# A change to a kernel

A Trainium2 kernel in Tile for eight cores. Each change is traced through the code before it is run; then its result is given, and at the end why.

## The inputs

From the reference program:

~~~python
kernel_name = 'mk_prb_d1_jaxref_r4_2d4126'
~~~

The reference program's inputs, by name, type and shape, before any split over the cores:

~~~text
L0_attn_x: bfloat16 [8, 512, 256]
L0_attn_W_q: bfloat16 [256, 256]
L0_attn_b_q: bfloat16 [256]
L0_attn_W_k: bfloat16 [256, 256]
L0_attn_b_k: bfloat16 [256]
L0_attn_W_v: bfloat16 [256, 256]
L0_attn_b_v: bfloat16 [256]
L0_attn_W_o: bfloat16 [256, 256]
L0_attn_b_o: bfloat16 [256]
L0_attn_rel_k_table: bfloat16 [5, 16]
L0_attn_rel_v_table: bfloat16 [5, 16]
L0_ffn_W_r: bfloat16 [256, 256]
L0_ffn_W_k: bfloat16 [256, 256]
L0_ffn_W_v: bfloat16 [256, 256]
L0_ffn_mu_r: bfloat16 [256]
L0_ffn_mu_k: bfloat16 [256]
~~~

## The kernel

This version passes the check below.

~~~python
import math
import ml_dtypes
import numpy as np
import concourse.replica_groups as rg
from concourse import bass, mybir
from concourse.libnrt import PhysicalAddress
ET = mybir.EngineType
AF = mybir.ActivationFunctionType
ALU = mybir.AluOpType
BF = mybir.dt.bfloat16
F32 = mybir.dt.float32
NCORES = 8
NJ = 4
LIMIT = 41472.0
ORDER = """
warm bn0 ag0 mab sq0 bn1 rc0 ag1 xn0 sq1 tbl bcol rc1 tr0 xn1 eT0 tr1 ebc bn2 K0 eT1 ag2 Q0 bn3 vb K1 eK0 qA0
V0 ag3 eK1 qB0 Q1 rs2 eV0 D1 SC0 SC1 eQ1 E0 misc rvd xn3 D0 xn2 qf0 qA1 E1 tr2 emisc qB1 wtv xb3 R SC2 pdA1
eT2 xb2 SC3 E2 pdA0 Q2 M1 ewv ma0 dgA E3 eQ2 wtr M2 SC4 ewr peA K2 sQ0 E4 qA2 SC5 xb1 eK2 wtk pem E5 M0 V2 qB2
pdB0 SC6 ewk mm0 SC7 xd E6 AV0 AV1 pdB1 sk1 xmr1 E7 md0 SC8 xmr0 dgB E8 M4 SC9 M7 nr0 xmk0 rr00 rr01 E9 nm0
SC10 M5 M6 eV2 AV4 E10 AV5 AV2 xmk1 rr10 M9 rr11 sk0 gR peB SC11 sQ1 th0 ma1 kk10 th1 kk11 mm1 SC12 E11 ek1
gmm kk00 E12 M8 SC13 M3 gr1 ma2 kk01 E13 ma3 gtr SC14 ek0 M12 AV3 E14 md1 SC15 mm3 gr2 kv1 E15 SC16 nr1 M13
eF1 mm2 kv0 E16 nm1 ot0 SC17 eF0 xb0 AV8 E17 AV9 ifV AV10 eO0 M16 AV7 pz0 AV11 pj0 AV6 M17 yo0 md2 SC18 X0 nr2
SC19 nm2 E18 ot1 pz1 ot2 eO1 AV13 AV17 E19 eO2 AV18 pj1 pz2 pj2 yo1 AV14 yo2 AV15 X1 AV12 md30 X2 md31 AV19
nr30 AV16 nm30 nr31 ot30 pz3 nm31 eO30 ot31 pj30 eO31 pj31 yo3 X3
"""
NC_ = 128 + 8 + 2 + 2
def input_shard_spec():
    return {"L0_attn_x": (("core_a", "core_b", "hbm"), None, None)}
def _consts():
    c = np.zeros((128, NC_), np.float32)
    p = np.arange(128)
    c[p, p] = 1.0
    c[p, 128 + p // 16] = 1.0
    c[:, 136] = (p // 16) % 2 == 0
    c[:, 137] = (p // 16) % 2 == 1
    c[0, 138:140] = -1.0
    c[1, 138] = 1.0
    c[2, 139] = 1.0
    return c.astype(ml_dtypes.bfloat16)
def _mask():
    m = (np.arange(128) // 16) % 2 == 0
    return np.repeat(m[:, None], 512, axis=1).astype(ml_dtypes.bfloat16)
def _addr(arm, rank):
    base = arm.logical - arm.logical % NCORES
    return PhysicalAddress.from_phys(rg.logical_to_physical_core_id(base + rank, trn_type="TRN2"))
def kernel(tc, ins, outs):
    nc = tc.nc
    x, out = ins["L0_attn_x"], outs[0]
    W = {k: ins["L0_attn_W_" + k] for k in "qkvo"}
    B = {k: ins["L0_attn_b_" + k] for k in "qkvo"}
    FW = {k: ins["L0_ffn_W_" + k] for k in "rkv"}
    mu = {k: ins["L0_ffn_mu_" + k] for k in "rk"}
    rk, rv = ins["L0_attn_rel_k_table"], ins["L0_attn_rel_v_table"]
    cdram = nc.inline_tensor(_consts(), name="kconsts")
    mdram = nc.inline_tensor(_mask(), name="kmask")
    V, S, G, T = nc.vector, nc.scalar, nc.gpsimd, nc.tensor
    with (
        tc.sbuf_pool(name="sb", bufs=1) as sb,
        tc.psum_pool(name="pss", bufs=2) as pss,
        tc.psum_pool(name="pso", bufs=1) as pso,
        tc.psum_pool(name="psm", bufs=3) as psm,
        tc.manual_schedule(),
    ):
        def tl(shape, name, dt=BF):
            return sb.tile(shape, dt, name=name)
        def pm(shape, name, dt=F32):
            return psm.tile(shape, dt, name=name, tag="m")
        every = [tl([128, NCORES, 256], f"every{j}") for j in range(NJ)]
        Y = [tl([128, 256], f"y{j}") for j in range(NJ)]
        X = tl([128, 4, 256], "X")
        cst = tl([128, NC_], "cst")
        rows = tl([1, 2, 256], "rows")
        bvb, bob, rvb = tl([128, 256], "bvb"), tl([128, 256], "bob"), tl([128, 48], "rvb")
        rkrep = tl([5, 8, 16], "rkrep")
        w = {k: tl([128, 2, 256], "w" + k) for k in "qkvo"}
        fw = {k: tl([128, 2, 256], "fw" + k) for k in "rkv"}
        ident, b8, D = cst[:, 0:128], cst[:, 128:136], cst[0:5, 138:140]
        xv = x[0].rearrange("(j p) c -> p j c", p=128)
        def ld(e, t, src):
            e.dma_start(out=t, in_=src)
        def wsrc(a):
            return a[:, :].rearrange("(a p) d -> p a d", p=128)
        def row(e, i, src):
            ld(e, rows[:, i], src[:].unsqueeze(0))
        ones = tl([128, 512], "ones")
        bq = tl([128, 2, 128], "bq")
        V.memset(bq[:], 0.0)
        maskA = tl([128, 2, 256], "maskA")
        S.preload_act_table_set("sqrt_and_others")
        ld(nc.sync, X[:, 0], xv[:, 0])
        ld(nc.scalar, cst[:], cdram[:, :])
        ld(nc.sync, X[:, 1], xv[:, 1])
        ld(nc.sync, w["k"][:], wsrc(W["k"]))
        ld(nc.sync, w["q"][:], wsrc(W["q"]))
        ld(nc.sync, X[:, 2:4], xv[:, 2:4])
        ld(G, bq[0:1].rearrange("p a b -> p (a b)"), B["q"][:].unsqueeze(0))
        ld(nc.sync, w["v"][:], wsrc(W["v"]))
        ld(nc.sync, maskA[:].rearrange("p a b -> p (a b)"), mdram[:, :])
        ld(nc.sync, bvb[:], B["v"][:].unsqueeze(0).to_broadcast([128, 256]))
        ld(nc.sync, rvb[:], rv[0:3, :].rearrange("r d -> (r d)").unsqueeze(0).to_broadcast([128, 48]))
        ld(nc.sync, rkrep[:], rk[:, :].unsqueeze(1).to_broadcast([5, 8, 16]))
        row(nc.sync, 0, mu["r"])
        row(nc.sync, 1, mu["k"])
        ld(nc.sync, fw["r"][:], wsrc(FW["r"]))
        ld(nc.sync, fw["k"][:], wsrc(FW["k"]))
        ld(nc.sync, bob[:], B["o"][:].unsqueeze(0).to_broadcast([128, 256]))
        ld(nc.sync, fw["v"][:], wsrc(FW["v"]))
        wov = W["o"][:, :].rearrange("(t g r) d -> t r g d", t=2, g=2)
        for t in range(2):
            ld(nc.sync, w["o"][64 * t : 64 * t + 64], wov[t])
        with tc.collective(
            replica_groups=[list(range(NCORES))], shared_outs=[e[:] for e in every], sems=NJ
        ) as cc:
            xnT = tl([128, 2, 514], "xnT")
            KT = tl([128, 2, 514], "KT")
            QAB = tl([128, 2, 2, 512], "QAB")
            VV = tl([128, 4, 2, 16, 17], "VV")
            eps = tl([128, 1], "eps", F32)
            vb = tl([128, 16, 16], "vb")
            nhalf = tl([128, 2], "nhalf", F32)
            okm = tl([128, 2, 128], "okm", mybir.dt.uint16)
            rvd = tl([128, 2, 17], "rvd")
            OT = tl([128, 4, 2, 128], "OT")
            warm = tl([128, 512], "warm")
            V.memset(warm[:], 0.0)
            V.memset(ones[:], 1.0)
            V.memset(eps[:], 1e-5)
            G.memset(nhalf[:], -0.5)
            G.memset(xnT[:, :, 0:2], 0.0)
            G.memset(KT[:, :, 0:2], 0.0)
            G.memset(VV[:, :, 1, :, 16:17], 1.0)
            G.memset(VV[0:1, 0, 0], 0.0)
            G.memset(rvd[:, :, 16:17], 0.0)
            G.memset(okm[:], 1)
            G.memset(OT[:], 0.0)
            def warmup(n):
                ps = pss.tile([128, 2, 512], F32, name="pswarm", tag="s")
                for i in range(n):
                    T.matmul(ps[:, i % 2], lhsT=warm[:, 0:128], rhs=warm[:], start=True, stop=True, skip_group_check=True)
            st = tl([128, 4, 6], "st", F32)
            mv = tl([128, 4, 2], "mv", F32)
            ve = tl([128, 4], "ve", F32)
            rstd = tl([128, 4], "rstd", F32)
            nmr = tl([128, 4], "nmr", F32)
            xn = tl([128, 4, 256], "xn")
            def stats(j):
                V.bn_stats(st[:, j], X[:, j])
                V.bn_aggr(mv[:, j], st[:, j])
            def rs(j0, n):
                s = slice(j0, j0 + n)
                G.tensor_scalar(ve[:, s], mv[:, s, 1], 1e-5, None, ALU.add)
                G.tensor_tensor(rstd[:, s], ve[:, s], nhalf[:, 0:n], ALU.pow)
            def rs_act(j):
                S.activation(ve[:, j : j + 1], mv[:, j, 1:2], AF.Sqrt, bias=eps[:])
            def xnorm(j):
                V.tensor_scalar(xn[:, j], X[:, j], mv[:, j, 0:1], rstd[:, j : j + 1], ALU.subtract, ALU.mult)
            def xnorm_act(j):
                G.tensor_scalar(nmr[:, j : j + 1], mv[:, j, 0:1], rstd[:, j : j + 1], -1.0, ALU.mult, ALU.mult)
                S.activation(xn[:, j], X[:, j], AF.Identity, bias=nmr[:, j : j + 1], scale=rstd[:, j : j + 1])
            psT_ = {}
            def tr(j0, n):
                ps = psT_[j0] = pm([128, 2, n * 128], "psT", BF)
                for j in range(j0, j0 + n):
                    for c in range(2):
                        T.transpose(
                            ps[:, c, 128 * (j - j0) : 128 * (j - j0) + 128], xn[:, j, 128 * c : 128 * c + 128], ident
                        )
            def eT(j0, n):
                V.tensor_copy(xnT[:, :, 2 + 128 * j0 : 2 + 128 * (j0 + n)], psT_[j0][:])
            mAB = tl([128, 2], "mAB", F32)
            def qk_mm(nm, j0, n):
                biased = nm == "q" and j0 == 0
                qk_tile(nm, j0, n)
                ps = ps_[nm, j0]
                for t in range(2):
                    if biased:
                        T.matmul(
                            ps[:, t], lhsT=bq[:, t], rhs=ones[:, 0 : 128 * n], start=(t == 0), stop=False,
                            skip_group_check=True,
                        )
                    for c in range(2):
                        T.matmul(
                            ps[:, t], lhsT=w[nm][:, c, 128 * t : 128 * t + 128],
                            rhs=xnT[:, c, 2 + 128 * j0 : 2 + 128 * (j0 + n)],
                            start=(not biased and c == 0 and t == 0), stop=(c == 1), skip_group_check=True,
                        )
            bcol = tl([128, 2], "bcol", F32)
            def bcol_pe():
                ps = ps_["bcol"] = pm([128, 2], "psbc")
                for t in range(2):
                    T.matmul(
                        ps[:, t : t + 1], lhsT=bq[:, t], rhs=ones[:, 0:1], start=(t == 0), stop=True, skip_group_check=True
                    )
            def e_bcol():
                V.tensor_copy(bcol[:], ps_["bcol"][:])
            Qf = tl([128, 2, 512], "Qf")
            ps_ = {}
            def qk_tile(nm, j0, n):
                if j0 == 0:
                    if "qk0" not in ps_:
                        ps_["qk0"] = pss.tile([128, 2, 512], F32, name="psqk0", tag="s")
                    ps_[nm, j0] = ps_["qk0"][:, "kq".index(nm), 0:256].rearrange("p (a b) -> p a b", a=2)
                else:
                    ps_[nm, j0] = pm([128, 2, 128 * n], "ps" + nm)[:]
            def qk_pe(nm, j0, n):
                qk_mm(nm, j0, n)
            def ev_k(j0, n):
                s = slice(2 + 128 * j0, 2 + 128 * (j0 + n))
                V.tensor_copy(KT[:, :, s], ps_["k", j0])
            def ev_q(j0, n):
                s = slice(128 * j0, 128 * (j0 + n))
                V.tensor_tensor(
                    Qf[:, :, s], ps_["q", j0], bcol[:].unsqueeze(2).to_broadcast([128, 2, 128 * n]), ALU.add
                )
            def q_a(j0, n):
                s = slice(128 * j0, 128 * (j0 + n))
                V.tensor_tensor(QAB[:, 0, :, s], Qf[:, :, s], maskA[:, :, 0 : 128 * n], ALU.mult)
            def q_b(j0, n):
                s = slice(128 * j0, 128 * (j0 + n))
                V.tensor_tensor(QAB[:, 1, :, s], Qf[:, :, s], QAB[:, 0, :, s], ALU.subtract)
            U = [(0, 0, 0), (0, 0, 1)]
            U += [(1, 1, 0), (1, 1, 1), (0, 1, 0), (0, 1, 1)]
            U += [(k, 2, t) for k in (2, 1, 0) for t in range(2)]
            U += [(k, 3, t) for t in range(2) for k in (3, 2, 0, 1)]
            PT = {u: tl([128, 8, 128], f"PT{u[0]}{u[1]}{u[2]}") for u in U}
            pst_ = {}
            def score(u):
                k, j, gp = u
                ps = pss.tile([128, 2, 2, 256], F32, name="pssc", tag="s")
                for t in range(2):
                    for b in range(2):
                        r = 64 * gp + 32 * b
                        T.matmul(
                            ps[:, b, t],
                            lhsT=KT[r : r + 32, t, 2 + 128 * k : 130 + 128 * k],
                            rhs=QAB[r : r + 32, :, t, 128 * j : 128 * j + 128],
                            start=True, stop=True, skip_group_check=True,
                        )
                pst_[u] = ps
            def expu(u):
                k, j, gp = u
                S.activation(
                    PT[u][:].rearrange("p h q -> p (h q)"), pst_[u][:].rearrange("p b t x -> p (b t x)"), AF.Exp, scale=0.25
                )
            def maskp(u):
                k, j, gp = u
                if k == j:
                    G.affine_select(
                        PT[u][:], PT[u][:], [[0, 8], [1, 128]], ALU.is_ge, 0.0, base=-2, channel_multiplier=-1
                    )
                elif k == j - 1:
                    a = PT[u][96:128, :, 0:1]
                    G.affine_select(a, a, [[0, 8], [0, 1]], ALU.is_ge, 0.0, base=30, channel_multiplier=-1)
            po = {}
            def av(u):
                k, j, gp = u
                first = j not in po
                if first:
                    po[j] = pso.tile([128, 272], F32, name="po", tag="o")
                for t in range(2):
                    for b in range(2):
                        for e in range(2):
                            h = 8 * gp + 4 * t + 2 * b + e
                            T.matmul(
                                po[j][:, 17 * h : 17 * h + 17], lhsT=PT[u][:, 4 * b + 2 * t + e],
                                rhs=VV[:, k, 1, h], start=(first and t + b + e == 0), stop=False,
                                skip_group_check=True,
                            )
            def av_md(j, gp=None):
                hs = slice(0, 16) if gp is None else slice(8 * gp, 8 * gp + 8)
                for m in range(2):
                    T.matmul(
                        po[j][:, 17 * hs.start : 17 * hs.stop], lhsT=ident,
                        rhs=md[:, j, m, hs].rearrange("p h d -> p (h d)"),
                        start=False, stop=(m == 1), skip_group_check=True,
                    )
            def hperm(a):
                return a.rearrange("p (t g r) -> p g t r", t=2, g=2)
            def vproj(jp):
                ps = ps_["v", jp] = pm([128, 2, 256], "psv")
                for jj in range(2):
                    j = 2 * jp + jj
                    for c in range(2):
                        T.matmul(
                            ps[:, jj], lhsT=xnT[:, c, 2 + 128 * j : 130 + 128 * j], rhs=hperm(w["v"][:, c]),
                            start=(c == 0), stop=(c == 1),
                        )
            def eV(jp):
                ps = ps_["v", jp]
                V.tensor_tensor(
                    VV[:, 2 * jp : 2 * jp + 2, 1, :, 0:16], ps[:].rearrange("p j (h d) -> p j h d", d=16),
                    vb[:].unsqueeze(1).to_broadcast([128, 2, 16, 16]), ALU.add,
                )
                j0 = 2 * jp
                nc.sync.dma_start(out=VV[1:128, j0 : j0 + 2, 0], in_=VV[0:127, j0 : j0 + 2, 1])
                lo = max(j0, 1)
                nc.sync.dma_start(out=VV[0:1, lo : j0 + 2, 0], in_=VV[127:128, lo - 1 : j0 + 1, 1])
            rd = tl([128, 6], "rd", F32)
            R = tl([128, 2, 8], "R")
            def misc_b():
                ps = ps_["misc"] = pm([128, 8], "psmisc")
                T.matmul(ps[:, 0:2], lhsT=rkrep[:].rearrange("r h d -> r (h d)"), rhs=D, start=True, stop=True)
                for wi in range(2):
                    for c in range(2):
                        T.matmul(
                            ps[:, 2 + 2 * wi + c : 3 + 2 * wi + c], lhsT=rows[:, wi, 128 * c : 128 * c + 128],
                            rhs=ones[0:1, 0:1], start=True, stop=True,
                        )
            def e_misc():
                V.tensor_copy(rd[:], ps_["misc"][:, 0:6])
            def mk_R():
                for m in range(2):
                    V.tensor_scalar(R[:, m], b8, rd[:, m : m + 1], None, ALU.mult)
            pd = tl([128, 2, 2, 512], "pd")
            pe = tl([128, 4, 2, 16], "pe")
            md = tl([128, 4, 2, 16, 17], "md")
            def pdm(hf, m):
                s = slice(256 * hf, 256 * hf + 256)
                V.tensor_tensor(
                    pd[:, m, :, s], Qf[:, :, s], KT[:, :, 1 + m + 256 * hf : 257 + m + 256 * hf], ALU.mult
                )
            def diag_j(ps, s, first=True):
                for t in range(2):
                    o = ps.rearrange("p m (g t r) -> p t m g r", g=2, t=2)[:, t]
                    T.matmul(
                        o, lhsT=Qf[:, t, s], rhs=R[:].rearrange("p m (g r) -> p m g r", g=2), start=(first and t == 0), stop=False,
                        skip_group_check=True,
                    )
                    for m in range(2):
                        T.matmul(o[:, m], lhsT=pd[:, m, t, s], rhs=b8, start=False, stop=True, skip_group_check=True)
            def diag_pe(hf):
                ps = ps_["pst", hf] = pm([128, 2, 2, 16], "pst")
                for jj in range(2):
                    j = 2 * hf + jj
                    diag_j(ps[:, jj], slice(128 * j, 128 * j + 128), jj == 0)
            def pexp(hf):
                S.activation(pe[:, 2 * hf : 2 * hf + 2], ps_["pst", hf][:], AF.Exp, scale=0.25)
            def md_add(j):
                V.tensor_tensor(md[:, j], VV[:, j], rvd[:].unsqueeze(2).to_broadcast([128, 2, 16, 17]), ALU.add)
            def md_mul(j):
                G.tensor_tensor(md[:, j], md[:, j], pe[:, j].unsqueeze(3).to_broadcast([128, 2, 16, 17]), ALU.mult)
            rl = tl([128, 4, 16], "rl", F32)
            On = tl([128, 4, 16, 16], "On")
            def pov(j):
                return po[j][:].rearrange("p (h d) -> p h d", d=17)
            def nrec(j, hs):
                V.reciprocal(rl[:, j, hs], pov(j)[:, hs, 16])
            def nmul(j, hs):
                V.tensor_tensor(
                    On[:, j, hs], pov(j)[:, hs, 0:16],
                    rl[:, j, hs].unsqueeze(2).to_broadcast([128, hs.stop - hs.start, 16]), ALU.mult,
                )
            def ot(j, cs):
                ps = ps_["ot", j, cs[0]] = pm([128, len(cs), 128], "pot", BF)
                for i, c in enumerate(cs):
                    T.transpose(ps[:, i], On[:, j, 8 * c : 8 * c + 8, :].rearrange("p h d -> p (h d)"), ident)
            def eO(j, cs):
                n = len(cs)
                V.copy_predicated(OT[:, j, cs[0] : cs[0] + n], okm[:, 0:n], ps_["ot", j, cs[0]][:])
            py = {}
            xb = tl([128, 4, 256], "xb")
            def xbias(j):
                G.tensor_tensor(xb[:, j], X[:, j], bob[:], ALU.add)
            def proj0(j):
                py[j] = pm([128, 256], "py")
                T.matmul(py[j][:], lhsT=ident, rhs=xb[:, j], start=True, stop=False)
            def proj(j, cs):
                for c in cs:
                    T.matmul(py[j][:], lhsT=OT[:, j, c], rhs=w["o"][:, c], start=False, stop=(c == 1))
            def yout(j):
                V.tensor_tensor(Y[j][:], py[j][:], F[:, j], ALU.add)
            ov = out[:, :, :].rearrange("b (j p) c -> j p b c", p=128)
            def exchange(j):
                for arm in tc.SwitchCoreId(engines=[ET.Pool, ET.SP], n=128):
                    rank = arm.logical % NCORES
                    root = _addr(arm, 0)
                    if rank != 0:
                        mask = rg.get_dma_mask_from_physical(arm.pa.phys, root.phys)
                        cc.remote_dma(
                            every[j][:, rank, :], Y[j][:], remote_sem=cc.sems[j],
                            pid=root.pnc, routing_id=root.rid, dma_engine_mask=mask,
                        )
                    else:
                        if j == 0:
                            cc.wait_entry_barrier(synchronizes=[])
                        n = 0
                        for r in range(1, NCORES):
                            src = _addr(arm, r)
                            n += bin(rg.get_dma_mask_from_physical(src.phys, arm.pa.phys)).count("1")
                        nc.sync.dma_start(out=ov[j][:, 0], in_=Y[j][:])
                        cc.wait_inc(cc.sems[j], n, acquire=[every[j][:]])
                        nc.sync.dma_start(out=ov[j][:, 1:8], in_=every[j][:, 1:8])
            wT = tl([128, 2, 2, 256], "wT")
            xd = tl([128, 2, 512], "xd")
            xm = tl([128, 2, 2, 512], "xm")
            wvT = tl([128, 2, 256], "wvT")
            th = tl([128, 4, 256], "th")
            ka = tl([128, 2, 512], "ka")
            kr = tl([128, 2, 512], "kr")
            F = tl([128, 4, 256], "F")
            def wtr(nm):
                ps = ps_["w", nm] = pm([128, 2, 256], "pswt", BF)
                for a in range(2):
                    for c in range(2):
                        T.transpose(ps[:, c, 128 * a : 128 * a + 128], fw[nm][:, a, 128 * c : 128 * c + 128], ident)
            def e_wv():
                V.tensor_scalar(wvT[:], ps_["w", "v"][:], 0.5, None, ALU.mult)
            def e_w(nm):
                V.tensor_copy(wT[:, "rk".index(nm)], ps_["w", nm][:])
            def xdiff():
                V.tensor_tensor(xd[:], xnT[:, :, 2:514], xnT[:, :, 1:513], ALU.subtract)
            def xmix(nm, c):
                wi = "rk".index(nm)
                V.scalar_tensor_tensor(
                    xm[:, wi, c], xd[:, c], rd[:, 2 + 2 * wi + c : 3 + 2 * wi + c], xnT[:, c, 1:513], ALU.mult, ALU.add
                )
            def ffn_r(jp, jj):
                if jj == 0:
                    ps_["r", jp] = pm([128, 2, 256], "psr")
                s = slice(256 * jp + 128 * jj, 256 * jp + 128 * jj + 128)
                for c in range(2):
                    T.matmul(ps_["r", jp][:, jj], lhsT=xm[:, 0, c, s], rhs=wT[:, 0, c], start=(c == 0), stop=(c == 1))
            def th_(jp):
                S.activation(th[:, 2 * jp : 2 * jp + 2], ps_["r", jp][:], AF.Tanh, scale=0.5)
            def ffn_k(dch, c):
                if c == 0:
                    ps_["kk", dch] = pm([128, 512], "psk")
                T.matmul(
                    ps_["kk", dch][:], lhsT=wT[:, 1, c, 128 * dch : 128 * dch + 128], rhs=xm[:, 1, c],
                    start=(c == 0), stop=(c == 1),
                )
            def e_k(dch):
                ps = ps_["kk", dch][:]
                V.tensor_scalar(kr[:, dch], ps, 0.0, None, ALU.max)
                V.tensor_tensor(ka[:, dch], kr[:, dch], kr[:, dch], ALU.mult)
            def ffn_v(jp):
                ps = ps_["kv", jp] = pm([128, 2, 256], "pskv")
                for jj in range(2):
                    j = 2 * jp + jj
                    for dch in range(2):
                        T.matmul(
                            ps[:, jj], lhsT=ka[:, dch, 128 * j : 128 * j + 128], rhs=wvT[:, dch],
                            start=(dch == 0), stop=(dch == 1),
                        )
            def eF(jp):
                V.scalar_tensor_tensor(
                    F[:, 2 * jp : 2 * jp + 2], th[:, 2 * jp : 2 * jp + 2], 1.0, ps_["kv", jp][:], ALU.add, ALU.mult
                )
            def vbias():
                for t in range(2):
                    G.tensor_tensor(
                        vb[:].rearrange("p (g t r) d -> p g t r d", g=2, t=2)[:, :, t],
                        bvb[:].rearrange("p (t g r d) -> p t g r d", t=2, g=2, d=16)[:, t],
                        rvb[:, 0:16].unsqueeze(1).unsqueeze(1).to_broadcast([128, 2, 4, 16]), ALU.add,
                    )
            def rvdiff():
                G.tensor_tensor(
                    rvd[:, :, 0:16], rvb[:, 16:48].rearrange("p (m d) -> p m d", m=2),
                    rvb[:, 0:16].unsqueeze(1).to_broadcast([128, 2, 16]), ALU.subtract,
                )
            def qf0():
                G.tensor_tensor(Qf[:, :, 0:128], QAB[:, 0, :, 0:128], QAB[:, 1, :, 0:128], ALU.add)
            sqk = tl([128, 2, 2, 512], "sqk")
            R2 = tl([128, 16], "R2")
            red = tl([128, 3], "red")
            m3 = tl([1, 3], "m3", F32)
            bound = tl([1, 1], "bound", F32)
            safe = tl([1, 1], "safe", mybir.dt.int32)
            def sq_k(t):
                G.tensor_tensor(sqk[:, 1, t], KT[:, t, 2:514], KT[:, t, 2:514], ALU.mult)
            def sq_q(t):
                V.tensor_tensor(sqk[:, 0, t], Qf[:, t], Qf[:, t], ALU.mult)
            def g_rel():
                r = R[:].rearrange("p m h -> p (m h)")
                V.tensor_tensor(R2[:], r, r, ALU.mult)
            def g_norms():
                ps = ps_["gn"] = pm([128, 3, 4, 16], "psgn")
                T.matmul(
                    ps[:, 2], lhsT=ones[:, 0:128], rhs=R2[:].unsqueeze(1).to_broadcast([128, 4, 16]),
                    start=True, stop=True, skip_group_check=True,
                )
                for i in range(2):
                    for t in range(2):
                        for j in range(4):
                            T.matmul(
                                ps[:, i, j, 8 * t : 8 * t + 8], lhsT=sqk[:, i, t, 128 * j : 128 * j + 128], rhs=b8,
                                start=False, stop=True, skip_group_check=True,
                            )
            def g_max():
                V.tensor_reduce(red[:], ps_["gn"][:].rearrange("p a j h -> p a (j h)"), mybir.AxisListType.X, ALU.max)
            scr_ = {}
            def g_tr():
                scr_["t"] = pm([128, 512], "psgt")
                ps = ps_["gt"] = scr_["t"][0:1, 0:384].rearrange("p (a k) -> p a k", a=3)
                for i in range(3):
                    T.matmul(
                        ps[:, i], lhsT=red[:, i : i + 1], rhs=ident, start=(i == 0), stop=True, skip_group_check=True
                    )
            def g_flag():
                V.tensor_reduce(m3[:], ps_["gt"], mybir.AxisListType.X, ALU.max)
                V.scalar_tensor_tensor(bound[:], m3[:, 1:2], m3[:, 2:3], m3[:, 0:1], ALU.add, ALU.mult)
                V.tensor_scalar(safe[:], bound[:], LIMIT, None, ALU.is_le)
            def slow_path():
                dsc, Z, ebase = tl([128, 2, 16], "dsc", F32), tl([128, 514], "Z", F32), tl([128, 514], "ebase", F32)
                mx, ls, P = tl([128, 1], "mx", F32), tl([128, 1], "ls", F32), tl([128, 512], "Pslow")
                PTs, dv, o1 = tl([128, 4, 128], "PTs"), tl([128, 2, 16], "dv", F32), tl([128, 16], "o1", F32)
                o2, b8f, qm = tl([128, 16, 16], "o2"), tl([128, 8], "b8f", F32), tl([128, 128], "qm")
                vj, nm = tl([128, 2, 16, 17], "vj"), tl([128, 896], "nmask", F32)
                scr = scr_["t"]
                G.memset(ebase[:], math.e)
                G.memset(nm[:], 0.0)
                G.affine_select(nm[:], nm[:], [[-1, 896]], ALU.is_ge, -1e30, base=382, channel_multiplier=1)
                G.tensor_copy(b8f[:], b8)
                with tc.For_i(0, 4, 1, hint_engines=(), name="slowj") as j:
                    s = bass.ds(j * 128, 128)
                    ps = scr[:, 0:32].rearrange("p (m h) -> p m h", m=2)
                    diag_j(ps, s)
                    V.tensor_copy(dsc[:], ps)
                    V.tensor_copy(vj[:], VV[:, bass.ds(j, 1)].rearrange("p j m h d -> p (j m) h d"))
                    with tc.If(j == 0):
                        V.memset(dsc[0:1, 0], -1e30)
                    V.tensor_tensor(
                        vj[:, :, :, 0:16], vj[:, :, :, 0:16],
                        rvd[:, :, 0:16].unsqueeze(2).to_broadcast([128, 2, 16, 16]), ALU.add,
                    )
                    with tc.For_i(0, 4, 1, hint_engines=(), name="slowh") as r2:
                        for g in range(2):
                            for t in range(2):
                                h0 = 8 * g + 4 * t
                                hd = bass.ds(r2 + h0, 1)
                                V.tensor_scalar(qm[:], Qf[:, t, s], b8f[:, bass.ds(r2 + 4 * g, 1)], None, ALU.mult)
                                T.matmul(scr[:], lhsT=qm[:], rhs=KT[:, t, 2:514], start=True, stop=True)
                                V.scalar_tensor_tensor(
                                    Z[:, 0:512], scr[:], 0.25, nm[:, bass.ds(384 - j * 128, 512)], ALU.mult, ALU.add
                                )
                                V.tensor_scalar(
                                    Z[:, 512:514], dsc[:, :, hd].rearrange("p m h -> p (m h)"), 0.25, None, ALU.mult
                                )
                                V.tensor_reduce(mx[:], Z[:], mybir.AxisListType.X, ALU.max)
                                V.tensor_scalar(Z[:], Z[:], mx[:], None, ALU.subtract)
                                G.tensor_tensor(Z[:], ebase[:], Z[:], ALU.pow)
                                V.tensor_reduce(ls[:], Z[:], mybir.AxisListType.X, ALU.add)
                                V.reciprocal(ls[:], ls[:])
                                V.tensor_scalar(Z[:], Z[:], ls[:], None, ALU.mult)
                                V.tensor_copy(P[:], Z[:, 0:512])
                                for k in range(4):
                                    ks = slice(128 * k, 128 * k + 128)
                                    T.matmul(
                                        scr[:, ks], lhsT=P[:, ks], rhs=ident, start=(k == 0), stop=True,
                                        skip_group_check=True,
                                    )
                                V.tensor_copy(PTs[:].rearrange("p k q -> p (k q)"), scr[:])
                                pa = scr[:, 0:16]
                                for k in range(4):
                                    T.matmul(
                                        pa, lhsT=PTs[:, k],
                                        rhs=VV[:, k, 1, hd, 0:16].rearrange("p h d -> p (h d)"), start=(k == 0), stop=(k == 3),
                                    )
                                V.tensor_copy(dv[:], vj[:, :, hd, 0:16].rearrange("p m h d -> p m (h d)"))
                                V.scalar_tensor_tensor(o1[:], dv[:, 0], Z[:, 512:513], pa, ALU.mult, ALU.add)
                                V.scalar_tensor_tensor(
                                    o2[:, hd].rearrange("p h d -> p (h d)"), dv[:, 1], Z[:, 513:514], o1[:], ALU.mult, ALU.add
                                )
                    for c in range(2):
                        T.matmul(
                            scr[:, 128 * c : 128 * c + 128], lhsT=o2[:, 8 * c : 8 * c + 8].rearrange("p h d -> p (h d)"),
                            rhs=ident, start=(c == 0), stop=True, skip_group_check=True,
                        )
                    V.tensor_copy(OT[:, bass.ds(j, 1)].rearrange("p j c q -> p (j c q)"), scr[:, 0:256])
                G.memset(okm[:], 0)
            def guard():
                r = nc.values_load(
                    safe[:], min_val=0, max_val=1, skip_runtime_bounds_check_because="a comparison writes it: 0 or 1",
                )
                with tc.If(r != 1, preferred_fallthrough_block=True, name="slow"):
                    slow_path()
            def dummy(n):
                ps = pm([128, 512], "psdum")
                for i in range(n):
                    T.matmul(ps[:], lhsT=warm[:, 0:128], rhs=warm[:], start=True, stop=True, skip_group_check=True)
            allh = slice(0, 16)
            hh = (slice(0, 8), slice(8, 16))
            def qmask0(e):
                def f():
                    S.activation(QAB[:, e, :, 0:128], ps_["q", 0], AF.Copy, scale=mAB[:, e : e + 1])
                return f
            ops = {
                "warm": lambda: warmup(7),
                "mab": lambda: V.tensor_copy(mAB[:], cst[:, 136:138]),
                "tbl": lambda: S.preload_act_table_set("exp_and_others"),
                "bcol": bcol_pe, "ebc": e_bcol, "rs2": lambda: rs(2, 2),
                "vb": vbias, "rvd": rvdiff, "misc": misc_b, "emisc": e_misc, "R": mk_R, "qf0": qf0,
                "dgA": lambda: diag_pe(0), "dgB": lambda: diag_pe(1), "peA": lambda: pexp(0), "peB": lambda: pexp(1),
                "pem": lambda: G.memset(pe[0:1, 0, 0], 0.0),
                "wtr": lambda: wtr("r"), "wtk": lambda: wtr("k"), "wtv": lambda: wtr("v"), "ewv": e_wv,
                "ewr": lambda: e_w("r"), "ewk": lambda: e_w("k"), "xd": xdiff,
                "qA0": qmask0(0), "qB0": qmask0(1),
                "qA1": lambda: q_a(1, 1), "qB1": lambda: q_b(1, 1), "qA2": lambda: q_a(2, 2), "qB2": lambda: q_b(2, 2),
            }
            def add(name, fn, *a):
                ops[name] = lambda: fn(*a)
            for j in range(4):
                add(f"bn{j}", V.bn_stats, st[:, j], X[:, j])
                add(f"ag{j}", V.bn_aggr, mv[:, j], st[:, j])
                add(f"xn{j}", xnorm, j)
                add(f"ma{j}", md_add, j)
                add(f"mm{j}", md_mul, j)
                add(f"pz{j}", proj0, j)
                add(f"xb{j}", xbias, j)
                add(f"yo{j}", yout, j)
                add(f"X{j}", exchange, j)
            for j in range(3):
                add(f"md{j}", av_md, j)
                add(f"nr{j}", nrec, j, allh)
                add(f"nm{j}", nmul, j, allh)
                add(f"ot{j}", ot, j, [0, 1])
                add(f"eO{j}", eO, j, [0, 1])
                add(f"pj{j}", proj, j, [0, 1])
            for g in range(2):
                add(f"md3{g}", av_md, 3, g)
                add(f"nr3{g}", nrec, 3, hh[g])
                add(f"nm3{g}", nmul, 3, hh[g])
                add(f"ot3{g}", ot, 3, [g])
                add(f"eO3{g}", eO, 3, [g])
                add(f"pj3{g}", proj, 3, [g])
                add(f"sq{g}", rs_act, g)
                add(f"rc{g}", V.reciprocal, rstd[:, g : g + 1], ve[:, g : g + 1])
                add(f"xmr{g}", xmix, "r", g)
                add(f"xmk{g}", xmix, "k", g)
                add(f"V{2 * g}", vproj, g)
                add(f"eV{2 * g}", eV, g)
                add(f"pdA{g}", pdm, 0, g)
                add(f"pdB{g}", pdm, 1, g)
                for h in range(2):
                    add(f"kk{g}{h}", ffn_k, g, h)
                    add(f"rr{g}{h}", ffn_r, g, h)
                add(f"ek{g}", e_k, g)
                add(f"th{g}", th_, g)
                add(f"kv{g}", ffn_v, g)
                add(f"eF{g}", eF, g)
            for i, (j, n) in enumerate([(0, 1), (1, 1), (2, 2)]):
                add(f"tr{i}", tr, j, n)
                add(f"eT{i}", eT, j, n)
                for c in "kq":
                    add(f"{c.upper()}{i}", qk_pe, c, j, n)
                add(f"eK{i}", ev_k, j, n)
                add(f"eQ{i}", ev_q, j, n)
            for i, u in enumerate(U):
                add(f"SC{i}", score, u)
                add(f"E{i}", expu, u)
                add(f"M{i}", maskp, u)
                add(f"AV{i}", av, u)
            for t in range(2):
                add(f"sk{t}", sq_k, t)
                add(f"sQ{t}", sq_q, t)
            ops.update(gR=g_rel, gmm=g_norms, gr1=g_max, gtr=g_tr, gr2=g_flag, ifV=guard)
            for i in range(10):
                add(f"D{i}", dummy, 1)
            for name in ORDER.split():
                ops[name]()
~~~

## The check

Each version is built for the chip and then run in the instruction-level simulator with its race detector on. The run must end, and the outputs must be finite and agree with the reference within bounds. A version can fail by a data race, a semaphore race, a deadlock, NaN or inf, wrong values, a read of memory that it has not written, or a refusal by the build. The simulator fills memory that was never written with NaN and refuses most reads of bytes that still belong to an earlier tile. Tile gives a tile its slot at its first write; tiles of one tag take their slots in the order in which the code first writes them, while other ready work may be reordered; a deadlock over slots is found when the kernel is built. The race detector takes semaphore waits and drains, with what follows from them, as order. Queue order serves between TensorE's matmuls and transposes, except in the row-tile case below; on another engine it does not order a compute instruction's write after an earlier compute instruction's read, whatever the distance. It also counts as data races, when nothing orders them, two engines on one PSUM bank and 32-partition quadrant, reads included; two matmuls from different row tiles of one tiling mode into one bank and quadrant; and two Pool instructions in which different Q7 cores both read or both write the same 16 partitions, the cores being counted from each operand's start partition. A wait on an engine's compute instruction covers its earlier compute instructions. Most reads of SBUF or PSUM bytes last written under another tensor's name are refused, padding included.

## Change 1, to the kernel above

~~~diff
--- before.py
+++ after.py
@@ -13,15 +13,15 @@
 NJ = 4
 LIMIT = 41472.0
 ORDER = """
-warm bn0 ag0 mab sq0 bn1 rc0 ag1 xn0 sq1 tbl bcol rc1 tr0 xn1 eT0 tr1 ebc bn2 K0 eT1 ag2 Q0 bn3 vb K1 eK0 qA0
-V0 ag3 eK1 qB0 Q1 rs2 eV0 D1 SC0 SC1 eQ1 E0 misc rvd xn3 D0 xn2 qf0 qA1 E1 tr2 emisc qB1 wtv xb3 R SC2 pdA1
-eT2 xb2 SC3 E2 pdA0 Q2 M1 ewv ma0 dgA E3 eQ2 wtr M2 SC4 ewr peA K2 sQ0 E4 qA2 SC5 xb1 eK2 wtk pem E5 M0 V2 qB2
-pdB0 SC6 ewk mm0 SC7 xd E6 AV0 AV1 pdB1 sk1 xmr1 E7 md0 SC8 xmr0 dgB E8 M4 SC9 M7 nr0 xmk0 rr00 rr01 E9 nm0
-SC10 M5 M6 eV2 AV4 E10 AV5 AV2 xmk1 rr10 M9 rr11 sk0 gR peB SC11 sQ1 th0 ma1 kk10 th1 kk11 mm1 SC12 E11 ek1
-gmm kk00 E12 M8 SC13 M3 gr1 ma2 kk01 E13 ma3 gtr SC14 ek0 M12 AV3 E14 md1 SC15 mm3 gr2 kv1 E15 SC16 nr1 M13
-eF1 mm2 kv0 E16 nm1 ot0 SC17 eF0 xb0 AV8 E17 AV9 ifV AV10 eO0 M16 AV7 pz0 AV11 pj0 AV6 M17 yo0 md2 SC18 X0 nr2
-SC19 nm2 E18 ot1 pz1 ot2 eO1 AV13 AV17 E19 eO2 AV18 pj1 pz2 pj2 yo1 AV14 yo2 AV15 X1 AV12 md30 X2 md31 AV19
-nr30 AV16 nm30 nr31 ot30 pz3 nm31 eO30 ot31 pj30 eO31 pj31 yo3 X3
+warm bn0 ag0 mab sq0 bn1 rc0 ag1 xn0 sq1 tbl bcol rc1 tr0 xn1 ebc eT0 tr1 bn3 K0 eT1 ag3 Q0 bn2 vb K1 eK0 qA0
+V0 ag2 eK1 qB0 Q1 rs2 eV0 D3 SC0 SC1 eQ1 E0 misc rvd xn3 D1 qA1 D2 qf0 emisc xn2 E1 D0 R tr2 xb3 qB1 wtv pdA1
+SC2 eT2 xb1 ewv SC3 E2 Q2 pdA0 M1 gR ma0 wtr dgA E3 eQ2 M0 SC4 ewr K2 peA qA2 E4 xd pem M3 SC5 V2 eK2 E5 AV0
+mm0 qB2 AV1 wtk xmr0 SC6 M5 SC7 xmr1 M4 E6 md0 sk0 pdB0 rr00 nr0 E7 rr01 eV2 SC8 M6 pdB1 rr10 th0 nm0 SC9 sQ1
+sk1 E8 AV4 sQ0 AV3 rr11 ewk AV5 E9 xmk0 SC10 M8 xb0 gmm ma1 th1 M2 xmk1 D5 E10 SC11 gr1 dgB ma2 mm1 gtr E11
+ma3 AV2 kk00 gr2 SC12 M7 peB SC13 E12 md1 kk10 mm2 nr1 kk01 nm1 E13 kk11 SC14 ek0 AV8 mm3 AV6 E14 AV10 AV11
+ifV ek1 AV7 ot1 M13 ot0 M12 SC15 SC16 eO1 E15 kv1 eO0 M9 xb2 kv0 eF1 E16 AV9 md2 eF0 pz0 pj0 M16 nr2 SC17 yo0
+SC18 nm2 E17 pz1 pj1 X0 ot2 pz2 yo1 AV13 E18 AV14 eO2 M17 SC19 X1 AV12 E19 AV15 pj2 md30 AV17 yo2 md31 AV18
+nr30 X2 AV19 nm30 AV16 D7 nr31 ot30 nm31 eO30 ot31 D8 eO31 pz3 pj30 pj31 D4 yo3 D6 X3
 """
 NC_ = 128 + 8 + 2 + 2
 def input_shard_spec():
@@ -196,10 +196,8 @@
             Qf = tl([128, 2, 512], "Qf")
             ps_ = {}
             def qk_tile(nm, j0, n):
-                if j0 == 0:
-                    if "qk0" not in ps_:
-                        ps_["qk0"] = pss.tile([128, 2, 512], F32, name="psqk0", tag="s")
-                    ps_[nm, j0] = ps_["qk0"][:, "kq".index(nm), 0:256].rearrange("p (a b) -> p a b", a=2)
+                if j0 == 0 and nm == "q":
+                    ps_[nm, j0] = pss.tile([128, 2, 128], F32, name="psq0", tag="s")[:]
                 else:
                     ps_[nm, j0] = pm([128, 2, 128 * n], "ps" + nm)[:]
             def qk_pe(nm, j0, n):
@@ -252,25 +250,33 @@
                     a = PT[u][96:128, :, 0:1]
                     G.affine_select(a, a, [[0, 8], [0, 1]], ALU.is_ge, 0.0, base=30, channel_multiplier=-1)
             po = {}
+            def po_key(j, g):
+                return (3, g) if j == 3 else j
             def av(u):
                 k, j, gp = u
-                first = j not in po
+                first = po_key(j, gp) not in po
                 if first:
-                    po[j] = pso.tile([128, 272], F32, name="po", tag="o")
+                    if (j, gp) == (3, 1):
+                        po[3, 1] = pm([128, 136], "po3")
+                    else:
+                        po[po_key(j, gp)] = pso.tile([128, 272], F32, name="po", tag="o")
+                p = po[po_key(j, gp)]
                 for t in range(2):
                     for b in range(2):
                         for e in range(2):
-                            h = 8 * gp + 4 * t + 2 * b + e
+                            h = 4 * t + 2 * b + e
+                            c = 17 * (h if j == 3 else 8 * gp + h)
                             T.matmul(
-                                po[j][:, 17 * h : 17 * h + 17], lhsT=PT[u][:, 4 * b + 2 * t + e],
-                                rhs=VV[:, k, 1, h], start=(first and t + b + e == 0), stop=False,
+                                p[:, c : c + 17], lhsT=PT[u][:, 4 * b + 2 * t + e],
+                                rhs=VV[:, k, 1, 8 * gp + h], start=(first and t + b + e == 0), stop=False,
                                 skip_group_check=True,
                             )
             def av_md(j, gp=None):
                 hs = slice(0, 16) if gp is None else slice(8 * gp, 8 * gp + 8)
+                p = po[po_key(j, gp)]
                 for m in range(2):
                     T.matmul(
-                        po[j][:, 17 * hs.start : 17 * hs.stop], lhsT=ident,
+                        p[:, 0 : 17 * (hs.stop - hs.start)], lhsT=ident,
                         rhs=md[:, j, m, hs].rearrange("p h d -> p (h d)"),
                         start=False, stop=(m == 1), skip_group_check=True,
                     )
@@ -341,13 +347,14 @@
                 G.tensor_tensor(md[:, j], md[:, j], pe[:, j].unsqueeze(3).to_broadcast([128, 2, 16, 17]), ALU.mult)
             rl = tl([128, 4, 16], "rl", F32)
             On = tl([128, 4, 16, 16], "On")
-            def pov(j):
-                return po[j][:].rearrange("p (h d) -> p h d", d=17)
+            def pov(j, hs):
+                n = hs.stop - hs.start
+                return po[po_key(j, hs.start // 8)][:, 0 : 17 * n].rearrange("p (h d) -> p h d", d=17)
             def nrec(j, hs):
-                V.reciprocal(rl[:, j, hs], pov(j)[:, hs, 16])
+                V.reciprocal(rl[:, j, hs], pov(j, hs)[:, :, 16])
             def nmul(j, hs):
                 V.tensor_tensor(
-                    On[:, j, hs], pov(j)[:, hs, 0:16],
+                    On[:, j, hs], pov(j, hs)[:, :, 0:16],
                     rl[:, j, hs].unsqueeze(2).to_broadcast([128, hs.stop - hs.start, 16]), ALU.mult,
                 )
             def ot(j, cs):
~~~

### Trace

1. Hunks in order.
 - ORDER: the whole issue order is replaced. Dummies D0 to D8 (D9 excepted) are spread through it and touch tag "m". AV, M, X, gate and FFN steps move.
 - `qk_tile`: the shared "psqk0" tile goes. K0 takes a tag "m" tile; Q0 takes a [128,2,128] F32 tile "psq0" of tag "s".
 - `po_key`, `av`, `av_md`: query block 3 gets two accumulators, (3,0) in `pso` and (3,1) as `pm([128, 136], "po3")`. Column offsets change.
 - `pov`, `nrec`, `nmul`: they read through the new key, with heads rebased to 0.

2. Are all operations still present, with no name unknown? The list holds E0-E19, SC0-SC19, AV0-AV19 (order 0,1,4,3,5,2,8,6,10,11,7,9,13,14,12,15,17,18,19,16), and M0-M9, 12, 13, 16, 17. Every masked unit (k==j or k==j-1) therefore keeps its mask. `for i in range(10)` defines every D used. No operation is lost.

3. Q0 in "psq0". The tile holds 2*128 fp32 = 1 KiB, inside one bank. For t=0 the bias matmul has `start=(t == 0)`, which clears the bank's bits. The two weight matmuls accumulate. For t=1 the bias matmul has start False onto clear bits, so it overwrites, as the Trainium skill's PSUM page states. All 256 columns are written before `qmask0` reads them. K0 has `start=(not biased and c == 0 and t == 0)`; t=1, c=0 overwrites and c=1 adds. Both views have shape [128,2,128], which suits `ev_k` and the QAB slice.

4. Tag "s", two slots: warm, psq0, SC0, SC1 and so on. SC1 needs qA0 and qB0, both listed earlier. SC2 needs E0, SC3 E1, SC4 E2, SC8 E6, SC12 E10, SC16 E14, SC19 E17; each precedes. The intermediate ones do as well. No cycle arises. Row tiles b=0 and b=1 stay in separate banks because the b stride is 512 fp32.

5. Tag "m", three slots: does any first write need a tile whose last reader comes later? The live sets by hand:
 - bcol, tr0; `ebc` and `eT0` empty them; tr1, K0; eT1; K1 (live K0, K1); eK0; V0; eK1; Q1; eV0; D3 beside Q1; eQ1.
 - misc with D1, D2; emisc; D0; tr2, wtv; eT2, ewv; Q2, wtr, dgA: three live. `eQ2` and `ewr` free two before K2; peA, then V2, eK2.
 - wtk, rr00 and V2 are three; `eV2` precedes rr10, again three; th0, ewk, then gmm; th1; D5; gr1; dgB, gtr.
 - kk00 makes dgB, gtr, kk0; `peB` precedes kk10. gtr stays until ifV; ek0 earlier; ek1 after. Then ot1, ot0; eO1; kv1; eO0; kv0; eF1, eF0.
 - pz0, yo0; pz1, ot2, pz2 are three; yo1, eO2; AV17 takes po3 beside pz2; yo2; D7, ot30; nm31, eO30; ot31, D8; eO31, pz3.
 Never more than three. Strict rotation works as well: tile i-3 is released before tile i each time, for instance ot31 needs po3, released by nm31, listed before it.

6. Tag "o", one slot. po0's last reader nm0 precedes AV4 (first of block 1). nm1 precedes AV8 (first of block 2). nm2 precedes AV13 (first of 3,0). All clear.

7. Indices of `av`. For j<3, gp=1, the last h=7: c = 17*15 = 255, slice 255:272. For j=3, h=7: c=119, slice 119:136, which fits [128,136]. The V operand stays `VV[:, k, 1, 8 * gp + h]`. In `av_md` with gp=1, p[:, 0:136] meets md heads 8:16, 8*17 = 136 columns. `pov(3, 8:16)` has key (3, 1) and views 136 columns as [128,8,17], matching rl and On slices of 8 heads.

8. Is each accumulator started once, before other units add? AV17 comes first for (3,1); its t=b=e=0 matmul has start True, clearing the bank, and its other seven overwrite clear bits. Then `md31` comes before AV18, AV19 and AV16. Its `stop=(m == 1)` ends nothing: the Trainium skill says last_mm has no observable effect, so the later three units still add. nr31 follows AV16, so it reads the full sum. For (3,0), AV13, 14, 12, 15 precede md30 and nr30. For block 2, units 8, 6, 10, 11, 7, 9 precede md2.

9. Producers before consumers in the new order. rs2 needs ag2 and ag3; both precede. R follows emisc; gR follows R; dgA follows R, pdA1 and pdA0. mm0 follows peA, pem and ma0; mm2 and mm3 follow peB. gmm follows sk0, sk1, sQ0, sQ1 and gR. kk01 and kk11 follow xmk1. kv1 follows ek0 and ek1. eF1 follows th1. Q2, V2 and K2 follow eT2. AV0 follows M0, AV2 follows M2, AV9 follows M9, AV16 follows M16.

10. The guard. ifV follows gr2, and every eO is listed after ifV, so `G.memset(okm[:], 0)` still protects OT from being overwritten when the slow path ran. The slow path uses only `scr_["t"]` in PSUM, while kk1 and po2 sit in other banks. KT, Qf, VV and rvd are complete by then.

11. M17 now stands after X0 on Pool. Could the root, held in `cc.wait_inc(cc.sems[j], n`, block something the peers need? Peers send Y[0] from their own yo0, which precedes X0 and needs no M17 of the root. Each semaphore is still per j, and X0 to X3 keep their order, with the entry wait in j == 0. The effect is delay only. Code under the collective is not printed.

12. Cross-engine PSUM access. The split puts nr30 and nm30 in a bank other than the one AV19 and AV16 write, and both tiles are tracked by name. K0 and Q0 also sit in different tiles from Q1 and K1. Dummy tiles have no readers; a successor in the slot follows in TensorE queue order, and full-height dummies and 32-row matmuls are not different row tiles of one tiling mode.

13. Weighing: no fault was met. The riskiest new access is po3 sharing the three "m" slots; it is closed by `yo2` and `nm31` preceding the allocations that need those slots. The forecast is that the version passes; the residue is unseen builder behaviour around X0 and the If.

Verdict before the run: it passes the check (chance of passing: 88 in 100).

### Result

The version passed the check.

## Why change 1 passed

A near version deadlocked:

~~~text
concourse.bass_interp.DeadlockException: Deadlock detected!
Tile pskv_679 (needed by I-680, InstMatmult from kernel.py::441) is waiting for a slot of tag 'm' of pool 'psm' (bufs=3); all of that tag's slots are held by pot_638, pot_649, psgt_632.
If the tiles on a line above must be live at the same time, raise bufs= for their tag or give some of them another tag.
Core 0, ins I-681, InstMatmult from kernel.py::441 deadlocked waiting for instruction I-680, InstMatmult from kernel.py::441 to start in instruction I-681
Core 0, ins I-682, InstMatmult from kernel.py::441 deadlocked waiting for instruction I-681, InstMatmult from kernel.py::441 to start in instruction I-682
[cut]
~~~

From that version to this one (the hunks that bear on the fault; 3 others are left out):

~~~diff
--- before.py
+++ after.py
@@ -14,13 +14,13 @@
 LIMIT = 41472.0
 ORDER = """
-warm bn0 ag0 mab sq0 bn1 rc0 ag1 xn0 sq1 tbl bcol rc1 tr0 xn1 ebc eT0 tr1 bn3 K0 eT1 bn2 Q0 eK0 vb K1 qA0 V0
-ag3 ag2 eK1 qB0 Q1 rs2 eV0 D1 SC0 SC1 eQ1 E0 misc rvd xn3 D3 emisc qA1 D2 qf0 xn2 D0 E1 qB1 tr2 R xb0 SC2 pdA0
-eT2 xb2 wtv E2 pdA1 SC3 ewv M1 Q2 ma1 E3 K2 ma0 eQ2 M2 SC4 eK2 SC5 E4 wtr M3 qA2 V2 ewr E5 wtk qB2 M4 dgA eV2
-sk0 SC6 peA gR xd SC7 E6 M5 AV4 ewk mm1 AV3 AV2 xmr0 AV5 E7 SC8 xmr1 M6 md1 E8 SC9 xmk0 rr00 M7 rr01 nr1 E9
-xmk1 SC10 rr10 pdB1 sk1 E10 rr11 nm1 kk00 sQ0 kk01 SC11 th0 pdB0 M9 pem M0 ek0 SC12 th1 dgB E11 kk10 mm0 sQ1
-kk11 ma3 AV0 E12 AV1 ek1 SC13 xb1 md0 peB E13 gmm M8 nr0 mm3 ma2 kv1 gr1 nm0 SC14 eF1 M13 gtr M12 E14 ot0 SC15
-gr2 ot1 AV8 E15 mm2 AV10 AV9 kv0 xb3 SC16 eF0 SC17 E16 ifV AV11 eO0 AV7 AV6 eO1 md2 M16 E17 SC18 nr2 pz0 nm2
-pj0 E18 pz1 M17 ot2 yo0 SC19 eO2 X0 pj1 E19 pz2 pj2 yo1 AV13 yo2 AV18 X1 AV14 AV16 X2 AV12 AV15 md30 AV17 nr30
-md31 AV19 nm30 nr31 ot30 pz3 nm31 eO30 ot31 pj30 eO31 pj31 yo3 X3
+warm bn0 ag0 mab sq0 bn1 rc0 ag1 xn0 sq1 tbl bcol rc1 tr0 xn1 ebc eT0 tr1 bn3 K0 eT1 ag3 Q0 bn2 vb K1 eK0 qA0
+V0 ag2 eK1 qB0 Q1 rs2 eV0 D3 SC0 SC1 eQ1 E0 misc rvd xn3 D1 qA1 D2 qf0 emisc xn2 E1 D0 R tr2 xb3 qB1 wtv pdA1
+SC2 eT2 xb1 ewv SC3 E2 Q2 pdA0 M1 gR ma0 wtr dgA E3 eQ2 M0 SC4 ewr K2 peA qA2 E4 xd pem M3 SC5 V2 eK2 E5 AV0
+mm0 qB2 AV1 wtk xmr0 SC6 M5 SC7 xmr1 M4 E6 md0 sk0 pdB0 rr00 nr0 E7 rr01 eV2 SC8 M6 pdB1 rr10 th0 nm0 SC9 sQ1
+sk1 E8 AV4 sQ0 AV3 rr11 ewk AV5 E9 xmk0 SC10 M8 xb0 gmm ma1 th1 M2 xmk1 D5 E10 SC11 gr1 dgB ma2 mm1 gtr E11
+ma3 AV2 kk00 gr2 SC12 M7 peB SC13 E12 md1 kk10 mm2 nr1 kk01 nm1 E13 kk11 SC14 ek0 AV8 mm3 AV6 E14 AV10 AV11
+ifV ek1 AV7 ot1 M13 ot0 M12 SC15 SC16 eO1 E15 kv1 eO0 M9 xb2 kv0 eF1 E16 AV9 md2 eF0 pz0 pj0 M16 nr2 SC17 yo0
+SC18 nm2 E17 pz1 pj1 X0 ot2 pz2 yo1 AV13 E18 AV14 eO2 M17 SC19 X1 AV12 E19 AV15 pj2 md30 AV17 yo2 md31 AV18
+nr30 X2 AV19 nm30 AV16 D7 nr31 ot30 nm31 eO30 ot31 D8 eO31 pz3 pj30 pj31 D4 yo3 D6 X3
 """
 NC_ = 128 + 8 + 2 + 2
~~~

The tightest place is tag "m" with three slots around the guard. "psgt", made by `scr_["t"] = pm([128, 512], "psgt")`, cannot be freed before `ifV`, because `slow_path` writes it through `scr = scr_["t"]`. Every `eO` is listed after `ifV`, so a "pot" written before it also stays held past it.

In this version the order runs `ifV ek1 AV7 ot1 M13 ot0`. Before `ifV` the tag holds "psgt" and the two "psk" tiles, and `ek0` frees one of those. `ifV` frees "psgt", `ek1` frees the other "psk", and `eO1` precedes `kv1`, `eO0` precedes `kv0`. Three are live until `ek0`, and no more than two from there to `kv0`.

The near version ran `gtr M12 E14 ot0 SC15 gr2 ot1 AV8 E15 mm2 AV10 AV9 kv0`, with `ifV` later and `eO0`, `eO1` after it. The message names those holders: pot_638, pot_649 and psgt_632. pskv_679, by the order the tile of `kv0`, needed a fourth slot whose release lay behind itself in the written order.

The kernel before the change wrote `kv0` before `ot0`, and `ot1` only after `ifV`.

The deciding rules are that a tile takes its slot at first write, as the check's text says, and that the kernel's `tc.manual_schedule()` keeps each engine in the written order, so that later steps cannot pass a first write that waits for a slot. The build finds this, so no chip is reached.

The trace in hindsight. Step 5 decided it: "gtr stays until ifV; ek0 earlier; ek1 after. Then ot1, ot0" is the count the near version breaks, and recounting gives at most three live "m" tiles throughout. Its rotation claim also holds; `ot1` writes the third tile of the tag after gtr, so strict rotation gives it gtr's slot, and it follows `ifV`.

Step 11 is false in its premise, "the root, held in `cc.wait_inc(cc.sems[j], n`". By default that call executes nothing and holds no engine; later accesses to `every[j]` wait, here the `nc.sync` DMA. So it does not delay M17.

Step 13 ranked po3 as riskiest; the `ifV` release was the place the near run broke. Steps 11 and 13 left builder behaviour around X0 and the If open; the pass settles that for the build and the simulator only.

To carry over. When an instruction order is rewritten under `tc.manual_schedule()`, recount the live tiles of a tag at each control block: a tile the block still uses, plus tiles whose readers are listed after it on an engine the block runs on, must, while held, leave a slot for every other first write listed before it on an engine the block runs on.
